# A change to a kernel

A Trainium2 kernel in Tile. Each change is traced through the code before it is run; then its result is given, and at the end why.

## The inputs

The reference program's inputs, by name, type and shape:

~~~text
x: float32 [3125, 256]
src: int32 [50000]
dst: int32 [50000]
edge_attr_64: float32 [50000, 64]
edge_type_16: int32 [50000]
edge_weight: float32 [50000]
edge_weight1: float32 [50000, 1]
node_type_100: int32 [3125]
node_vec1: float32 [3125, 1]
L0_gnn_weight: float32 [16, 256, 256]
L0_ffn_router_w: float32 [8, 256]
L0_ffn_w1: float32 [8, 256, 256]
L0_ffn_b1: float32 [8, 256]
L0_ffn_w2: float32 [8, 256, 256]
L0_ffn_b2: float32 [8, 256]
L1_gnn_embed_table: float32 [100, 256]
L1_gnn_W_dist: float32 [64, 256]
L1_gnn_b_dist: float32 [256]
L1_gnn_W_comb: float32 [512, 256]
L1_gnn_b_comb: float32 [256]
L1_ffn_attention_mask: float32 [8, 1, 1, 128]
L1_ffn_wr: float32 [256, 1]
L1_ffn_br: float32 [1]
L1_ffn_w1: float32 [256, 1024]
L1_ffn_b1: float32 [1024]
L1_ffn_w2: float32 [1024, 256]
L1_ffn_b2: float32 [256]
L2_gnn_W_self: float32 [256, 256]
L2_gnn_W_func: float32 [256, 256]
L2_gnn_W_att: float32 [1, 576]
L2_ffn_gate_w: float32 [256, 16]
L2_ffn_gate_b: float32 [16]
L2_ffn_w1: float32 [16, 256, 512]
L2_ffn_b1: float32 [16, 512]
L2_ffn_w2: float32 [16, 512, 256]
L2_ffn_b2: float32 [16, 256]
L2_ffn_gamma: float32 [256]
L2_ffn_beta: float32 [256]
L3_gnn_W_proj: float32 [256, 256]
L3_gnn_b_proj: float32 [256]
L3_gnn_W_l: float32 [256, 256]
L3_gnn_b_l: float32 [256]
L3_gnn_W_r: float32 [256, 256]
L3_gnn_gamma: float32 [256]
L3_gnn_beta: float32 [256]
L3_ffn_gamma: float32 [256]
L3_ffn_beta: float32 [256]
L3_ffn_Wr: float32 [256, 8]
L3_ffn_br: float32 [8]
L3_ffn_W1: float32 [8, 256, 512]
L3_ffn_b1: float32 [8, 512]
L3_ffn_W2: float32 [8, 512, 256]
L3_ffn_b2: float32 [8, 256]
~~~

## The kernel

This version passes the check below. Parts that the changes do not touch are left out, as marked.

~~~python
import math
from contextlib import ExitStack, contextmanager
import concourse.bass as bass
import concourse.tile as tile
from concourse import mybir
from concourse._compat import with_exitstack
from concourse.masks import make_identity
F32 = mybir.dt.float32
BF16 = mybir.dt.bfloat16
I32 = mybir.dt.int32
AF = mybir.ActivationFunctionType
OP = mybir.AluOpType
AX = mybir.AxisListType
PSUM = bass.MemoryType.PSUM
DRAM = bass.MemoryType.DRAM
EN = mybir.EngineType
P = 128
N = 3125
NT = 25
NP = NT * P
NV = N - (NT - 1) * P
D = 256
# ... lines 23 to 29 stand in the diff
LN_EPS = 1e-5
GB = 4
GR_BUFS = 9
ROWS = 24
W_BUFS = 2
GT = 5
# ... lines 36 to 39 left out
KB = -(-KEEP // P)
TN = P
TV = NV
NX = NP
NW = 392
NE = NW * P
NG = NW // 8
# ... lines 47 to 52 stand in the diff
    n = min(E, (t + n) * P * E / N)
    most = n + 6 * math.sqrt(n * (1 - n / E))
    return min(NG, math.ceil((most / P + 1) / 8) + 1)
DONE = [groups_before(t, n) for t, n in FLOWS]
LAST = [8 * g - 9 if g < NG else NW - 2 for g in DONE]
SEGS = [g - 1 if g < NG else NG for g in DONE]
# ... lines 59 to 61 left out
V_X, V_N, V_Q, V_M = 0, D, 2 * D, 2 * D + 2
# ... lines 63 to 69 left out
def places(n, chunk):
    return n * chunk[2] * chunk[3]
Q_SRC, Q_DST, Q_EW = range(3)
RW = 4
PERIOD = 2 * P * E // (N * P)
BG_EVERY, BG_FIRST, BG_THEN, BG_LAST, ZEROS = 2, 27, range(100, 116), 300, 150
@with_exitstack
def tile_gnn_ffn(ctx: ExitStack, tc: tile.TileContext, a: dict, out: bass.AP):
    nc = tc.nc
    per = ctx.enter_context(tc.tile_pool(name="per", bufs=1))
    small = ctx.enter_context(tc.tile_pool(name="small", bufs=2))
    dram = ctx.enter_context(tc.tile_pool(name="dram", bufs=1, space=DRAM))
    ctx.enter_context(nc.allow_non_contiguous_dma(reason="layouts of small operands"))
    banks = {}
    @contextmanager
    def psums(**bufs):
        with tc.tile_pool(name="psum", bufs=1, space=PSUM) as p:
            before = dict(banks)
            banks["pool"], banks["bufs"] = p, bufs
            yield
            banks.update(before)
    def ps(tag, shape):
        return banks["pool"].tile(shape, F32, name=tag, tag=tag, bufs=banks["bufs"][tag])
    flip = [0]
    def evac(dst, src):
        flip[0] ^= 1
        if flip[0]:
            nc.scalar.copy(dst, src)
        else:
            nc.vector.tensor_copy(dst, src)
    def bcast(src, n, pool, name):
        t = pool.tile([P, n], F32, name=name)
        nc.sync.dma_start(t, bass.AP(tensor=src.tensor, offset=src.offset, ap=[[0, P], [1, n]]))
        return t
    def words(t):
        return t.rearrange("q e -> (q e)").rearrange("(i o) -> i o", o=1)
    def gather(dst, table, idx):
        return nc.gpsimd.indirect_dma_start(
            out=dst, out_offset=None, in_=table, in_offset=bass.IndirectOffsetOnAxis(ap=idx, axis=0))
    def put(table, idx, src):
        return nc.gpsimd.indirect_dma_start(
            out=table, out_offset=bass.IndirectOffsetOnAxis(ap=idx, axis=0), in_=src, in_offset=None)
    def scatter(table, idx, src, group):
        st = put(table, idx, src)
        tc.declare_no_dep(st.ins, group=group, reason="each row has one place")
        tc.add_to_no_dep_group(group, st.ins)
    ident = per.tile([P, P], F32, name="ident")
    ones = per.tile([P, P], F32, name="ones")
    upper = per.tile([P, P], F32, name="upper")
    iota_f = per.tile([P, P], F32, name="iota_f")
    iota_p = per.tile([P, 1], F32, name="iota_p")
# ... lines 121 to 135 left out
    ews = per.tile([EP, ET], F32, name="ews")
    srcf = per.tile([EP, ET], F32, name="srcf")
    def flat(v):
        return v.rearrange("(p t) -> p t", p=EP)
    nc.gpsimd.memset(ones, 1.0)
    make_identity(nc, ident)
    nc.gpsimd.iota(iota_f, pattern=[[1, P]], base=0, channel_multiplier=0,
                   allow_small_or_imprecise_dtypes=True)
    nc.gpsimd.iota(iota_p, pattern=[[0, 1]], base=0, channel_multiplier=1,
                   allow_small_or_imprecise_dtypes=True)
    nc.gpsimd.affine_select(out=upper, in_=ones, compare_op=OP.is_gt, fill=0.0, base=0,
                            pattern=[[1, P]], channel_multiplier=-1)
# ... lines 148 to 151 left out
    nc.vector.tensor_single_scalar(valid, iota_p, float(NV), op=OP.is_lt)
    def rsq_steps(s, key, v, n, pool, pre="rs_", bufs=2):
        m = v.shape[0]
        ve = pool.tile([P, n], F32, name=f"{pre}v{n}", bufs=bufs)[:m]
        r = pool.tile([P, n], F32, name=f"{pre}r{n}", bufs=bufs)[:m]
        q = pool.tile([P, n], F32, name=f"{pre}q{n}", bufs=bufs)[:m]
        s[key] = r
        nc.vector.tensor_scalar_add(ve, v, LN_EPS)
        yield
        nc.vector.tensor_scalar(q.bitcast(I32), ve.bitcast(I32), 1, None, op0=OP.arith_shift_right)
        yield
        nc.vector.tensor_scalar(r.bitcast(I32), q.bitcast(I32), -1.0, float(0x5F3759DF), op0=OP.mult, op1=OP.add)
        yield
        for _ in range(3):
            nc.vector.scalar_tensor_tensor(q, r, -0.5, r, op0=OP.mult, op1=OP.mult)
            yield
            nc.vector.tensor_tensor(q, q, ve, op=OP.mult)
            yield
            nc.vector.scalar_tensor_tensor(r, q, 1.5, r, op0=OP.add, op1=OP.mult)
            yield
    def rsqrt(v, n, pool=small, bufs=2):
        s = {}
        for _ in rsq_steps(s, "r", v, n, pool, bufs=bufs):
            pass
        return s["r"]
    def ln(dst, src, n, gamma=None, beta=None):
        m = src.shape[0]
        st = small.tile([P, n, 6], F32, name=f"ln_st{n}")[:m]
        mv = small.tile([P, n, 2], F32, name=f"ln_mv{n}")[:m]
# ... lines 181 to 184 left out
        for t in range(n):
            nc.vector.tensor_scalar(dst[:, t, :], src[:, t, :], mv[:, t, 0:1], r[:, t : t + 1],
                                    op0=OP.subtract, op1=OP.mult)
            if gamma is not None:
                nc.vector.tensor_mul(dst[:, t, :], dst[:, t, :], gamma)
                nc.vector.tensor_add(dst[:, t, :], dst[:, t, :], beta)
    def groups(g):
        return [(t, min(g, NT - t)) for t in range(0, NT, g)]
    def transpose(dst, src, n, copy=evac):
        for k in range(2):
            pt = ps("tp", [P, n, P])
            for i in range(n):
                nc.tensor.transpose(pt[:, i, :], src[:, i, k * P : (k + 1) * P], ident)
            copy(dst[:, k, :].rearrange("p (i j) -> p i j", j=P), pt)
# ... lines 199 to 203 left out
    def top2_steps(lg, nt, n, pool, comb, res, pre=""):
        h = lg.shape[0]
        io = iota_f[:h, :n].unsqueeze(1).to_broadcast([h, nt, n])
        m = [pool.tile([P, nt], F32, name=f"{pre}t2_m{i}_{nt}")[:h] for i in range(2)]
        oh = [pool.tile([P, nt, n], F32, name=f"{pre}t2_o{i}_{nt}")[:h] for i in range(2)]
        w = pool.tile([P, nt, n], F32, name=f"{pre}t2_w_{nt}")[:h]
        ix = pool.tile([P, nt], F32, name=f"{pre}t2_ix_{nt}")[:h]
        def full(x):
            return x.unsqueeze(2).to_broadcast([h, nt, n])
        for i in range(2):
            nc.vector.tensor_reduce(m[i], lg, axis=AX.X, op=OP.max)
# ... lines 215 to 219 left out
            nc.vector.tensor_reduce(ix, w, axis=AX.X, op=OP.min)
            yield
            nc.vector.tensor_tensor(oh[i], io, full(ix), op=OP.is_equal)
            yield
            if i == 0:
                nc.vector.scalar_tensor_tensor(lg, oh[0], -BIG, lg, op0=OP.mult, op1=OP.add)
# ... lines 226 to 236 left out
        nc.vector.tensor_tensor(comb, oh[0], full(s), op=OP.mult)
        yield
        nc.vector.tensor_tensor(w, oh[1], full(d), op=OP.mult)
# ... lines 240 to 242 left out
        res["oh"], res["w"] = oh, (s, d)
    def top2(lg, nt, n, pool, comb):
        res = {}
        for _ in top2_steps(lg, nt, n, pool, comb, res):
            pass
        return res["oh"], res["w"]
    rec2 = dram.tile([E + P, 2], F32, name="rec2")
    dsr = dram.tile([EP + 1, ET], F32, name="dsr")
    tabt = dram.tile([NP * 16, 2 * D], F32, name="tabt")
    part0 = dram.tile([RB, D], F32, name="part0")
    part1 = dram.tile([FRONT + RB, D], F32, name="part1")
    tabr = dram.tile([NP, VW], F32, name="tabr")
    tab2 = dram.tile([NP, ZW], F32, name="tab2")
# ... lines 256 to 265 stand in the diff
        nc.vector.scalar_tensor_tensor(lof, hif, -128.0, dstf, op0=OP.mult, op1=OP.add)
        return hif, lof, dstf
    def onehots(eb, hif, lof, b):
        oh = eb.tile([EP, BT, 32], BF16, name="e_oh")
        ol = eb.tile([EP, BT, P], BF16, name="e_ol")
        s = slice(b * BT, (b + 1) * BT)
        nc.vector.tensor_tensor(oh, iota_f[:EP, :32].unsqueeze(1).to_broadcast([EP, BT, 32]),
                                hif[:, s].unsqueeze(2).to_broadcast([EP, BT, 32]), op=OP.is_equal)
        nc.vector.tensor_tensor(ol, iota_f[:EP, :].unsqueeze(1).to_broadcast([EP, BT, P]),
                                lof[:, s].unsqueeze(2).to_broadcast([EP, BT, P]), op=OP.is_equal)
        return oh, ol
    def before_nodes(pool, eb, hif, lof, pre):
        pc = ps("acc", [32, P])
        for b in range(ET // BT):
            oh, ol = onehots(eb, hif, lof, b)
            for i in range(BT):
                j = b * BT + i
                nc.tensor.matmul(pc, oh[:, i, :], ol[:, i, :], start=(j == 0), stop=(j == ET - 1))
        degr = pool.tile([32, P], F32, name=pre + "degr")
        deg = pool.tile([P, 32], F32, name=pre + "deg")
        beg = pool.tile([P, 32], F32, name=pre + "beg")
        tot = pool.tile([P, 32], F32, name=pre + "tot")
        run = pool.tile([P, 32], F32, name=pre + "run")
        nc.vector.tensor_copy(degr, pc)
        pt = ps("tp", [P, 32])
        nc.tensor.transpose(pt, degr, ident[:32, :32])
        nc.vector.tensor_copy(deg, pt)
        pb = ps("tp", [P, 2, 32])
        nc.tensor.matmul(pb[:, 0, :], upper, deg, start=True, stop=True)
        nc.tensor.matmul(pb[:, 1, :], ones, deg, start=True, stop=True)
        nc.vector.tensor_copy(tot, pb[:, 1, :])
        nc.vector.tensor_tensor_scan(run, ones[:, :32], tot, 0.0, op0=OP.mult, op1=OP.add)
        nc.vector.tensor_sub(run, run, tot)
        nc.vector.tensor_tensor(beg, run, pb[:, 0, :], op=OP.add)
        return beg
    w1st = ctx.enter_context(ExitStack())
    wb = w1st.enter_context(tc.tile_pool(name="wb", bufs=1))
# ... lines 303 to 305 left out
    wd = wb.tile([P, D], F32, name="w_d")
    bd = wb.tile([P, D], F32, name="w_bd")
    X0 = wb.tile([P, NT, D], F32, name="n_x")
    nrmW = wb.tile([P, NW], F32, name="e_nrm")
    codeW = wb.tile([P, NW], I32, name="e_code")
    dstW = wb.tile([P, NW], F32, name="e_dst")
# ... lines 312 to 328 stand in the diff
    def load_x(t, n):
        nc.sync.dma_start(X0[:, t : t + n, :], rows_of(a["x"], t, n))
    def load_rel(engine, k, r, n):
        engine.dma_start(wrel[:, k, r : r + n], a["L0_gnn_weight"][r : r + n, k * P : (k + 1) * P, :].rearrange("r p o -> p r o"))
# ... lines 333 to 354 stand in the diff
    def flat_row(i, n):
        return trow[i].rearrange("p t d -> p (t d)")[:, :n]
    def species(t):
# ... lines 358 to 443 stand in the diff
    def flatb():
        return bank().rearrange("p i d -> p (i d)")
    def tp(width):
        return flatb()[:, :width]
    class Search:
        def __init__(self, pool, bufs, m, node, begin, pre):
            self.pool, self.bufs, self.m, self.node, self.begin, self.pre = pool, bufs, m, node, begin, pre
            self.row = pool.tile([P, NT], F32, name=pre + "row")
            self.rowi = pool.tile([P, NT], I32, name=pre + "rowi")
            self.rows = {}
        def heads(self, t):
            junk = self.bufs.tile([P, EP], F32, name="q_heads")
            nc.vector.tensor_scalar(junk, first, self.node[:, t : t + 1], None, op0=OP.is_lt, op1=OP.add,
                                    accum_out=self.row[:, t : t + 1])
        def places(self, s):
            row = self.row[:, s]
            nc.vector.tensor_scalar(row, row, 1.0, None, op0=OP.max)
            nc.vector.tensor_copy(self.rowi[:, s], row)
            nc.vector.tensor_scalar(row, row, float(ET), -float(ET), op0=OP.mult, op1=OP.add)
        def fetch(self, t):
            self.rows[t] = self.bufs.tile([P, ET], F32, name="q_rows", bufs=3)
            gather(self.rows[t][: self.m], dsr, self.rowi[: self.m, t : t + 1])
        def count(self, t):
            r = self.rows.pop(t)
            m = self.m
            nc.vector.tensor_scalar(r[:m], r[:m], self.node[:m, t : t + 1], None, op0=OP.is_lt, op1=OP.add,
                                    accum_out=self.begin[:m, t : t + 1])
# ... lines 471 to 488 stand in the diff
        yield
    xn_of, xt_of = {}, {}
    def normed(t):
        r, b = scale.pop(t)
        xn_of[t] = pp.tile([P, D], F32, name="n_xn", bufs=2)
        nc.scalar.activation(xn_of[t], X0[:, t, :], AF.Identity, bias=b, scale=r)
    def flipped(t):
        xn = xn_of.pop(t)
        pt = bank()
        for k in range(2):
            nc.tensor.transpose(pt[:, 0, k * P : (k + 1) * P], xn[:, k * P : (k + 1) * P], ident)
        xt_of[t] = pp.tile([P, 2, P], F32, name="n_xt", bufs=2)
        nc.scalar.copy(xt_of[t].rearrange("p k c -> p (k c)"), pt[:, 0, :])
    tabv = tabt.rearrange("(n r) d -> n (r d)", r=16)
    stage = {}
    def chunk(c, pool):
        t, i = divmod(c, 8)
        if i % 2 == 0:
            o = stage[0] = pool.tile([P, 4, 2, D], F32, name="n_tst", bufs=4)
            e = trow[t // 5][:, t % 5, :].unsqueeze(1).to_broadcast([P, 4, D])
            if i % 4:
                nc.scalar.copy(o[:, :, 1, :], e)
            else:
                nc.vector.tensor_copy(o[:, :, 1, :], e)
        pt = ps("t", [P, 2, D])
        for k in range(2):
            nc.tensor.matmul(pt.rearrange("p r d -> p (r d)"), xt_of[t][:, k, :],
                             wrel[:, k, 2 * i : 2 * i + 2, :].rearrange("p r d -> p (r d)"), start=(k == 0), stop=(k == 1))
        o = i % 2 * 2
        nc.scalar.copy(stage[0][:, o : o + 2, 0, :], pt)
        if i % 2:
            nc.sync.dma_start(tabv[t * P : (t + 1) * P, (i - 1) * 4 * D : (i + 1) * 4 * D], stage[0].rearrange("p r h d -> p (r h d)"))
        if i == 1 and t + 1 < NT:
# ... lines 522 to 528 stand in the diff
        nc.sync.dma_start(dsr[1:, :], dstf)
        nc.sync.dma_start(dsr[:1, :], none)
        yield
        low = pp.tile([P, NW], I32, name="e_lowi")
        nc.vector.tensor_scalar(low, dstw, 31, None, op0=OP.bitwise_and)
        nc.vector.tensor_copy(lowW, low)
        yield
        lt = pp.tile([P, NW], F32, name="e_lt")
        ci = pp.tile([P, NW], I32, name="e_ci")
        nc.vector.tensor_single_scalar(lt, wgtw, CUTOFF, op=OP.is_lt)
        nc.vector.tensor_scalar(ci, wgtw, 1.0 / (2 * CUTOFF), None, op0=OP.mult)
        yield
        stt(cutW, ci, -2 * CUTOFF, wgtw, op0=OP.mult, op1=OP.add)
        nc.scalar.activation(cutW, cutW, AF.Abs)
        nc.scalar.activation(cutW, cutW, AF.Sin, bias=half_pi, scale=-math.pi / CUTOFF)
        yield
        nc.vector.tensor_scalar(cutW, cutW, 1.0, 0.5, op0=OP.add, op1=OP.mult)
        nc.vector.tensor_mul(cutW, cutW, lt)
        yield
        stt(codeW, srcw, 16.0, typw, op0=OP.mult, op1=OP.add)
        nc.vector.tensor_copy(dstW, dstw)
        yield
        nc.vector.tensor_copy(srcf, srci)
        pf = tp(EP)
        nc.tensor.transpose(pf, dstf[:, 0:1].to_broadcast([EP, P]), ident[:EP, :EP])
        nc.vector.tensor_copy(first, pf)
        yield
    def late_weights(pool, w):
        def loads(name, dst, src):
            w[name] = dst
            nc.sync.dma_start(dst, src)
# ... lines 560 to 562 left out
        def same(src, n):
            return bass.AP(tensor=src.tensor, offset=src.offset, ap=[[0, P], [1, n]])
# ... lines 565 to 577 left out
        for i in range(2):
            loads(f"aw{i}", pool.tile([P, D], F32, name=f"w_aw{i}", bufs=1), same(a["L2_gnn_W_att"][:, i * D : (i + 1) * D], D))
        loads("wr", pool.tile([P, D], F32, name="w_wr", bufs=1), same(a["L1_ffn_wr"], D))
        yield
    def first_zeros():
        nc.sync.dma_start(rec2[E:, :], zero[:, :2])
        for c in range(0, VW, ET):
            n = min(ET, VW - c)
# ... lines 586 to 588 left out
        for x, y in zip(xg2 + xg3, yg2 + yg3):
            w = y.shape[0] // P * D
            v = x[: y.shape[0], :].rearrange("(p r) d -> p (r d)", p=P)
            for c in range(0, w, ET):
                nc.sync.dma_start(v[:, c : min(w, c + ET)], zero[:, : min(w, c + ET) - c])
# ... lines 594 to 599 left out
    def all_edges(pt, ep):
        with tc.If(nc.values_load(bad_i[:1, :1], min_val=0, max_val=1) > 0):
            if True:
                iw = ep.tile([P, 2 * D], F32, name="at", bufs=1)[:, :NW]
                nc.gpsimd.iota(iw, pattern=[[1, NW]], base=0, channel_multiplier=0, allow_small_or_imprecise_dtypes=True)
                of = ep.tile([65, 1], F32, name="o_of")
                oi = ep.tile([65, 1], I32, name="o_oi")
                nc.vector.tensor_scalar(of, iota_p[:65], float(NE), None, op0=OP.mult)
                at = ep.tile([P, 1], F32, name="o_at")
                nc.vector.memset(at, 0.0)
                wd65 = ep.tile([P, D], F32, name="junk", bufs=1)[:65]
                nc.sync.dma_start(wd65[0:1, :], a["L1_gnn_b_dist"])
                nc.sync.dma_start(wd65[1:65, :], a["L1_gnn_W_dist"])
                codew = wb.tile([P, 4 * P], F32, name="f", bufs=F_BUFS)[:, :NW]
                nc.vector.tensor_copy(codew, codeW)
                sums = dram.tile([NP, 2 * D], F32, name="sums")
                v = sums.rearrange("(p r) d -> p (r d)", p=P)
                w = 2 * NT * D
                for c in range(0, w, ET):
                    nc.sync.dma_start(v[:, c : min(w, c + ET)], zero[:, : min(ET, w - c)])
                with tc.For_i(0, NW, 1):
                    col = ep.tile([P, 4], F32, name="o_col")
                    junk = ep.tile([P, NW], BF16, name="o_junk")
                    for i, v in enumerate((codew, dstW, nrmW, cutW)):
                        stt(junk, iw, at, v, op0=OP.is_equal, op1=OP.mult, accum_out=col[:, i : i + 1])
# ... lines 625 to 627 left out
                    ix = ep.tile([P, 4], I32, name="o_ix")
                    nc.vector.tensor_copy(ix[:, 1:2], col[:, 0:1])
                    nc.vector.tensor_copy(ix[:, 2:3], col[:, 1:2])
                    row = ep.tile([P, 2, D], F32, name="xn0", bufs=1)
                    xe = ep.tile([P, 2, D], F32, name="ag", bufs=1)
                    ft = ep.tile([65, P], F32, name="o_ft")
                    gather(row.rearrange("p i d -> p (i d)"), tabt, ix[:, 1:2])
                    gather(ft, words(a["attr_t"]), oi)
                    nc.tensor.matmul(pt[:, 0, :], ft, wd65, start=True, stop=True)
                    stt(xe[:, 0, :], pt[:, 0, :], col[:, 3:4], row[:, 1, :], op0=OP.mult, op1=OP.mult)
                    nc.vector.tensor_scalar(xe[:, 1, :], row[:, 0, :], col[:, 2:3], None, op0=OP.mult)
                    same = ep.tile([P, P], F32, name="o_same")
                    nc.tensor.transpose(pt[:, 0, :P], col[:, 1:2].to_broadcast([P, P]), ident)
                    nc.vector.tensor_scalar(same, pt[:, 0, :P], col[:, 1:2], None, op0=OP.is_equal)
                    nc.tensor.matmul(pt.rearrange("p i d -> p (i d)"), same, xe.rearrange("p i d -> p (i d)"), start=True, stop=True)
                    old = ep.tile([P, 2, D], F32, name="xn2", bufs=1)
                    gather(old.rearrange("p i d -> p (i d)"), sums, ix[:, 2:3])
                    nc.vector.tensor_add(old, old, pt)
                    put(sums, ix[:, 2:3], old.rearrange("p i d -> p (i d)"))
                for t in range(NT):
                    old = ep.tile([P, 2, D], F32, name="xn2", bufs=1)
                    nc.sync.dma_start(old.rearrange("p i d -> p (i d)"), sums[t * P : (t + 1) * P, :])
# ... lines 650 to 672 stand in the diff
        with tc.tile_pool(name="eb", bufs=2) as eb, psums(agg=1, pw=2, w=5):
            stage_two(eb, sh, (step for part in (by_degree(sh, w), records(sh)) for step in part), late_weights(sh, w), w)
    def stage_two(eb, sh, bg, loads, w):
        pairs = NW // 2
        rows, feats, hots, biased, bodies = {}, {}, {}, [], (part0, part1[FRONT:, :])
        def fetch_rows(k):
# ... lines 679 to 683 left out
        def fetch_feats(g):
            if g < NG:
                feats[g] = wb.tile([P, 4 * P], F32, name="f", bufs=F_BUFS)
                nc.sync.dma_start(feats[g], a["attr_2"][:, 4 * P * g : 4 * P * (g + 1)])
        def make_hots(g):
            if g < NG:
                s = hots[g] = [sh.tile([P, 8, 32], F32, name=f"s{i}", bufs=2) for i in range(2)]
                c = slice(8 * g, 8 * g + 8)
                nc.vector.tensor_tensor(s[1], iota_f[:, :32].unsqueeze(1).to_broadcast([P, 8, 32]),
                                        lowW[:, c].unsqueeze(2).to_broadcast([P, 8, 32]), op=OP.is_equal)
                for i, by in enumerate((nrmW, cutW)):
                    nc.vector.tensor_tensor(s[i], s[1], by[:, c].unsqueeze(2).to_broadcast([P, 8, 32]), op=OP.mult)
        def bias():
            for _ in range(2):
                pw = ps("pw", [P, 2, D])
                nc.scalar.copy(pw, bd.unsqueeze(1).to_broadcast([P, 2, D]))
                biased.append(pw)
        def four(k):
            f = feats[k // 4]
            for h in range(2):
                for b in range(2):
                    o, half = (k % 4 + h) * P, slice(64 * b, 64 * b + 64)
                    nc.tensor.matmul(biased[b][:, h, :], f[half, o : o + P], wd[half, :], start=False,
                                     stop=True, skip_group_check=True)
# ... lines 708 to 710 left out
        def add_up(g, i):
            s, pa = hots[g][i], ps("agg", [P, 2, D])
            part = bodies[i][g * SEG : (g + 1) * SEG, :]
            past = bodies[i][(g - 1) * SEG : g * SEG, :]
            for h in range(2):
                for j in range(4):
                    nc.tensor.matmul(pa[32 * j : 32 * j + 32, h, :], s[:, 2 * j + h, :],
                                     rows[4 * g + 2 * (j // 2) + h][:, j % 2, i * D : (i + 1) * D], start=True,
                                     stop=True, skip_group_check=True)
            o = sh.tile([P, 2 * D], F32, name="p_out", bufs=3)
            nc.scalar.copy(o, pa.rearrange("p h d -> p (h d)"))
            v = part.rearrange("(l w) d -> l w d", w=9)
# ... lines 723 to 734 left out
        def load_p(q, i):
            part = (part0, part1)[i][: FRONT * i + SEGS[q] * SEG, :]
# ... lines 737 to 745 left out
        def norm_steps(q, src, pre, put_):
# ... lines 747 to 749 left out
            mv = eb.tile([P, 2, 2], F32, name=pre + "mv", bufs=1)[:h]
# ... lines 751 to 758 left out
            nm = eb.tile([P, 2], F32, name=pre + "nm", bufs=1)[:h, :n]
# ... lines 760 to 835 left out
        def combine(q):
# ... lines 837 to 845 left out
            at = eb.tile([P, 2, 2 * P], F32, name="at", bufs=1)
# ... lines 847 to 877 left out
            for i in range(n):
                junk = eb.tile([P, D], F32, name="junk", bufs=1)
                t = FLOWS[q][0] + i
                hh = rows_in(t)
                stt(junk[:hh], v[:hh, i, V_M:], 1.0, w["wr"][:hh], op0=OP.mult, op1=OP.mult,
                    accum_out=wt[:hh, t : t + 1])
# ... lines 884 to 908 left out
        class Flow:
# ... lines 910 to 912 left out
            def step(self, slot, older, fast):
# ... lines 914 to 984 left out
        for _ in bg:
            pass
        for _ in zeros_:
            pass
    begI_of, kept = [], {}
    def ranks(sh):
        node = wb.tile([P, NT], F32, name="k_node")
        nc.vector.tensor_scalar(node, iota_f[:, :NT], float(P), iota_p, op0=OP.mult, op1=OP.add)
        beg = wb.tile([P, NT + 1], F32, name="k_beg")
# ... lines 994 to 1022 left out
        cnt = wb.tile([P, 4], F32, name="p_cnt")
# ... lines 1024 to 1050 left out
        nc.tensor.matmul(pk, ones, cnt, start=True, stop=True)
        bad = wb.tile([P, 1], F32, name="p_bad")
        good = wb.tile([P, 1], F32, name="p_good")
        nc.vector.tensor_reduce(bad, pk, axis=AX.X, op=OP.max)
# ... lines 1055 to 1076 left out
        kept.update(node=node, deg=deg, beg=beg)
    def degrees(sh):
        deg = kept["deg"]
        key = wb.tile([P, NT], F32, name="k_key")
        nc.vector.tensor_scalar(key, deg, 127.0, -1.0, op0=OP.min, op1=OP.mult)
        nc.vector.tensor_scalar_add(key, key, 127.0)
        def chosen(t, sh):
            s = sh.tile([P, P], F32, name="k_sel")
            nc.vector.tensor_scalar(s, iota_f, key[:, t : t + 1], None, op0=OP.is_equal)
            return s
        cum = wb.tile([P, P], F32, name="k_cum")
        nc.vector.memset(cum, 0.0)
        for t in range(NT):
            nc.vector.tensor_add(cum, cum, chosen(t, sh))
            if t % 2:
                yield
        pk = tp(P)
        nc.tensor.matmul(pk, ones, cum, start=True, stop=True)
        tot = wb.tile([P, P], F32, name="k_tot")
        base = wb.tile([P, P], F32, name="k_base")
        nc.vector.tensor_copy(tot, pk)
        nc.vector.tensor_tensor_scan(base, ones, tot, 0.0, op0=OP.mult, op1=OP.add)
        nc.vector.tensor_sub(base, base, tot)
        prev = wb.tile([P, P], F32, name="k_prev")
        nc.vector.memset(prev, 0.0)
        nc.vector.tensor_copy(prev[:1, :], base[:1, :])
        yield
        kept.update(prev=prev, chosen=chosen)
    def by_degree(sh, w):
        node, deg, beg = kept["node"], kept["deg"], kept["beg"]
# ... lines 1107 to 1117 left out
        for i in range(2):
            for k in range(2):
                junk = sh.tile([P, D], F32, name="w_junk", bufs=1)
# ... lines 1121 to 1145 left out
        for t0 in range(0, NT, 5):
# ... lines 1147 to 1160 left out
    def scores():
        pool = kept["pool"]
        a3 = bcast(a["L2_gnn_W_att"][:, 2 * D :], 64, wb, "b_a3")
        attr = a["edge_attr_64"].rearrange("(p t) d -> p t d", p=EP)
        rect = kept["rect"] = wb.tile([EP, ET, 2], F32, name="b_rect")
        nc.vector.tensor_copy(rect[:, :, 0], srcf)
        ats = {}
        def part(b):
            if b < ET:
                ats[b] = pool.tile([EP, AB, 64], F32, name="b_at", bufs=AHEAD + 1)
                for p in (slice(0, EP // 16 * 16), slice(EP // 16 * 16, EP)):
                    nc.sync.dma_start(ats[b][p], attr[p, b : b + AB, :])
        for b in range(0, AHEAD * AB, AB):
            part(b)
            if b % (2 * AB):
                yield
        for b in range(0, ET, AB):
            old = ats.pop(b)
            nc.vector.tensor_tensor(old, old, a3[:EP].unsqueeze(1).to_broadcast([EP, AB, 64]), op=OP.mult)
            nc.vector.tensor_reduce(rect[:, b : b + AB, 1], old, axis=AX.X, op=OP.add)
            part(b + AHEAD * AB)
            yield
    def records(sh):
# ... lines 1184 to 1212 left out
        nc.vector.tensor_reduce(mx, mo, axis=AX.X, op=OP.max)
# ... lines 1214 to 1226 left out
        at = pool.tile([P, NT], F32, name="rb_at")
# ... lines 1228 to 1242 left out
    with tc.tile_pool(name="f1", bufs=1) as fp, tc.tile_pool(name="f1b", bufs=2) as fb, psums(mm=3, y=3, tp=2):
# ... lines 1244 to 1252 left out
            pt = ps("tp", [P, n])
# ... lines 1254 to 1256 left out
        junk = fp.tile([P, NT], F32, name="f_junk")
# ... lines 1258 to 1261 left out
        nc.vector.tensor_scalar(junk, wtb, 0.0, None, op0=OP.is_ge, op1=OP.add, accum_out=c1)
# ... lines 1263 to 1267 left out
        nc.gpsimd.iota(digit, pattern=[[1, 16]], base=0, channel_multiplier=0)
        thr = fp.tile([P, 1], I32, name="f_thr")
        for sh in range(28, -1, -4):
# ... lines 1271 to 1276 left out
            cnt = fp.tile([P, 16], F32, name="f_cnt")
# ... lines 1278 to 1281 left out
            nc.vector.tensor_scalar(pick16[:, :n], total(cnt[:, :n], n, "f_t"), kk, None, op0=OP.is_ge, op1=OP.add,
                                    accum_out=c1)
# ... lines 1284 to 1298 left out
        with tc.If(tie > 0):
            with tc.tile_pool(name="f1t", bufs=1) as tp_:
                row = tp_.tile([P, NX], F32, name="f_row")
# ... lines 1302 to 1309 left out
                    pt = ps("tp", [P, P])
                    nc.tensor.transpose(pt, wtb[:, t : t + 1].to_broadcast([P, P]), ident)
                    nc.vector.tensor_copy(row[:, t * TN : (t + 1) * TN], pt[:, :TN])
                for t in range(NT):
                    w_ = wtb[:, t : t + 1]
                    nc.vector.tensor_scalar(less, row[:, :N], w_, None, op0=OP.is_gt, op1=OP.add,
                                            accum_out=cn[:, t, 0:1])
# ... lines 1317 to 1323 left out
        pm = ps("tp", [P, 2, NT])
# ... lines 1325 to 1332 left out
        hii = fp.tile([P, NT], I32, name="f_hii")
        hi = fp.tile([P, NT], F32, name="f_hi")
        nc.vector.tensor_copy(hii, inc)
        nc.vector.tensor_scalar(hii, hii, 7, None, op0=OP.arith_shift_right)
# ... lines 1337 to 1342 left out
        oh = fp.tile([P, NT, KB], F32, name="f_oh")
# ... lines 1344 to 1346 left out
        nc.vector.tensor_tensor(oh, oh, pick.unsqueeze(2).to_broadcast([P, NT, KB]), op=OP.mult)
# ... lines 1348 to 1365 left out
                ph = ps("mm", [P, n * P])
# ... lines 1367 to 1407 left out
    XX = np_.tile([P, NT, V_Q + 2], F32, name="XX")
    X, XN = XX[:, :, V_X : V_X + D], XX[:, :, V_N : V_N + D]
    ACC = np_.tile([P, NT, D], F32, name="ACC")
    xi = np_.tile([P, NT], I32, name="xi")
    def turned(dst, src, scale=None, bias=None):
        m = src.shape[0]
        pt = ps("tp", [P, 512])[:, : 2 * P].rearrange("p (k c) -> p k c", k=2)
# ... lines 1415 to 1443 left out
    class Plan:
# ... lines 1445 to 1461 left out
        def run(self, until=None, rings=()):
            while self.chains:
# ... lines 1464 to 1466 left out
                for c in self.chains:
                    engines, us, needs = c[3]
# ... lines 1469 to 1478 left out
                start, _, engine, c = min((b for b in best if b[0] <= first + 0.05), key=lambda b: (b[3][0], b[3][1], b[0], b[1]))
# ... lines 1480 to 1497 left out
    def turned_steps(TP, dst, src, f, us, scale=None, bias=None, which=("ACT",)):
# ... lines 1499 to 1501 left out
        pt = ps("tp", [P, 512])[:, : 2 * P].rearrange("p (k c) -> p k c", k=2)
# ... lines 1503 to 1508 left out
                (nc.vector.tensor_copy if plan[0].on == "DVE" else nc.scalar.copy)(dst, pt[:, :, :m])
# ... lines 1510 to 1518 left out
    def norm_steps(dst, src, n, pool, pre, ready, twice=False, which=("ACT",)):
        st = pool.tile([P, GT, 6], F32, name=pre + "st", bufs=1)
        mv = pool.tile([P, GT, 2], F32, name=pre + "mv", bufs=1)
        nm = pool.tile([P, GT], F32, name=pre + "nm", bufs=1)
# ... lines 1523 to 1553 left out
                xf = yield from turned_steps(R["tp"], xt, src[:, i, :], ready[i], us, *args, **kw)
# ... lines 1555 to 1568 left out
    class Experts:
        def __init__(self, key, n, act, chunks, pool, xg, yg, scale=None, bias=None):
# ... lines 1571 to 1588 left out
            self.pos = pool.tile([P, 2, NT], I32, name="ro_pos")
# ... lines 1590 to 1603 left out
        def route(self, c, t0, g, lg, f, residual, R, pre="ro_"):
# ... lines 1605 to 1611 left out
            oh, wts = res["oh"], res["w"]
# ... lines 1613 to 1638 left out
            mx, q, pf = small_("mx", [1]), small_("q", [2, GT])[:, :, :g], small_("pf", [2, GT])[:, :, :g]
# ... lines 1640 to 1681 left out
                pt = ps("tp", [P, 512])[:n, :P]
# ... lines 1683 to 1730 left out
        def run(self, c, R):
            pool, (_, _, m, k) = self.pool, self.chunks[c]
            cols = m * k
# ... lines 1734 to 1742 left out
                    pt = ps("tp", [P, 512])
# ... lines 1744 to 1765 left out
                    ph = ps("mm", [P, 512])[:, :cols]
# ... lines 1767 to 1792 left out
        def rest(self, tiles):
            n, pool = self.n, self.pool
            pt = ps("tp", [P, 512])
# ... lines 1796 to 1801 left out
            with tc.If(nc.values_load(ovi[:1, :1], min_val=0, max_val=1) > 0):
                ec = pool.tile([P, 1], F32, name="ro_ec")
                nc.vector.memset(ec, 0.0)
                with tc.For_i(0, n, 1):
                    row = pool.tile([P, 1], I32, name="ro_row")
# ... lines 1807 to 1820 left out
                            ph = ps("mm", [P, 512])[:, :P]
# ... lines 1822 to 1848 left out
    with tc.tile_pool(name="g2", bufs=2) as gp, \
            tc.tile_pool(name="w2", bufs=1) as wp, psums(tp=2, mm=2, y=1, u=2, pu=1):
# ... lines 1851 to 1922 left out
        def attend():
            for t in order2:
# ... lines 1925 to 1927 left out
                f = yield from turned_steps(R["tp"], xt, xn, xin[t], 0.36)
# ... lines 1929 to 1937 left out
                nm = gp.tile([P, 1], F32, name="g_nm")
# ... lines 1939 to 1984 left out
        def table3(tiles, pre, before, after):
            yield None, 0.0, (before,)
            t0, g = tiles[0], len(tiles)
# ... lines 1988 to 2001 left out
                f = yield from turned_steps(R["tp"], xt, XN[:, t, :], ready[i], 0.36, which=("ACT", "DVE"))
# ... lines 2003 to 2018 left out
        with tc.manual_schedule(engines={EN.PE, EN.DVE, EN.Activation, EN.Pool, EN.SP}):
# ... lines 2020 to 2039 left out
    with tc.tile_pool(name="w3", bufs=1) as wp:
# ... lines 2041 to 2047 left out
        with tc.tile_pool(name="g3", bufs=2) as gp, psums(tp=3, mm=4):
# ... lines 2049 to 2083 left out
                        py = ps("mm", [P, P])
# ... lines 2085 to 2092 left out
        mv = wp.tile([P, 2, 2], F32, name="c_mv")
# ... lines 2094 to 2097 left out
        nm = wp.tile([P, 2], F32, name="c_nm")
        stt(nm, mv[:, :, 0], -1.0, ga, op0=OP.mult, op1=OP.mult)
        nc.vector.tensor_add(be, be, nm)
        with tc.tile_pool(name="f3", bufs=1) as fp, psums(tp=2, mm=2, y=2, u=2):
# ... lines 2102 to 2213 left out
~~~

## The check

Each version is built for the chip and then run in the instruction-level simulator with its race detector on. The run must end, and the outputs must be finite and agree with the reference within bounds. A version can fail by a data race, a semaphore race, a deadlock, NaN or inf, wrong values, a read of memory that it has not written, or a refusal by the build. The simulator fills memory that was never written with NaN and refuses most reads of bytes that still belong to an earlier tile. Tile gives a tile its slot at its first write; tiles of one tag take their slots in the order in which the code first writes them, while other ready work may be reordered; a deadlock over slots is found when the kernel is built.

## Change 1, to the kernel above

~~~diff
--- before.py
+++ after.py
@@ -23,7 +23,7 @@
 E = 50000
 EP = 125
 ET = 400
-BT = 8
+BT = 4
 CUTOFF = 5.0
 BIG = 1e30
 LOWEST = -3.4e38
@@ -47,6 +47,7 @@
 SEG = 32 * 9
 RB = NG * SEG
 FRONT = NP + P
+LEAD = 16
 G_PAIRS, F_BUFS = 9, 4
 FLOWS = [(0, 1)] + [(t, 2) for t in range(1, NT, 2)]
 def groups_before(t, n):
@@ -256,10 +257,10 @@
     xg2, yg2, xg3, yg3 = ([dram.tile([places(n, c) + (k[0] == "x") * 2 * P * (c[1] - c[0]), D], F32, name=f"{k}_{i}") for i, c in enumerate(ch)]
                           for k, n, ch in (("xg2", 16, CH2), ("yg2", 16, CH2), ("xg3", 8, CH3), ("yg3", 8, CH3)))
     def split(pool, dsti, pre):
-        hii = pool.tile([EP, ET], I32, name=pre + "hii")
-        hif = pool.tile([EP, ET], F32, name=pre + "hif")
-        lof = pool.tile([EP, ET], F32, name=pre + "lof")
-        dstf = pool.tile([EP, ET], F32, name=pre + "dstf")
+        hii = wb.tile([P, 4 * P], F32, name="f", bufs=F_BUFS)[:EP, :ET].bitcast(I32)
+        hif = wb.tile([P, 4 * P], F32, name="f", bufs=F_BUFS)[:EP, :ET]
+        lof = wb.tile([P, 4 * P], F32, name="f", bufs=F_BUFS)[:EP, :ET]
+        dstf = wb.tile([P, 4 * P], F32, name="f", bufs=F_BUFS)[:EP, :ET]
         nc.vector.tensor_scalar(hii, dsti, 7, None, op0=OP.arith_shift_right)
         nc.vector.tensor_copy(hif, hii)
         nc.vector.tensor_copy(dstf, dsti)
@@ -312,17 +313,10 @@
     lowW = wb.tile([P, NW], F32, name="e_low")
     cutW = wb.tile([P, NW], F32, name="e_cut")
     unsorted = wb.tile([P, 1], F32, name="unsorted")
+    order = ExitStack()
+    order.enter_context(tc.manual_schedule(engines={EN.PE, EN.DVE, EN.Activation, EN.Pool, EN.SP}))
     prest = w1st.enter_context(ExitStack())
     pp = prest.enter_context(tc.tile_pool(name="pre", bufs=1))
-    dsti = pp.tile([EP, ET], I32, name="dsti")
-    nc.sync.dma_start(dsti, flat(a["dst"]))
-    d1 = pp.tile([EP, ET], I32, name="fl_d1")
-    nc.sync.dma_start(d1, flat(a["dst_n"]))
-    junk = pp.tile([EP, ET], F32, name="fl_junk")
-    cnt = pp.tile([EP, 1], F32, name="fl_cnt")
-    uns_i = wb.tile([1, 1], I32, name="uns_i")
-    zi = pp.tile([P, NT], I32, name="l_z")
-    nc.scalar.dma_start(zi, a["node_type_100"])
     def rows_of(table, t, n):
         return table[t * P : (t + n) * P, :].rearrange("(t p) d -> p t d", p=P)
     nc.gpsimd.memset(X0[:, NT - 1, :], 0.0)
@@ -333,22 +327,32 @@
     def loaded(t, src):
         nc.sync.dma_start(t, src)
         return t
-    load_x(0, 5)
-    for r, n in ((0, 4), (4, 12)):
+    zi = pp.tile([P, NT], I32, name="l_z")
+    nc.scalar.dma_start(zi, a["node_type_100"])
+    load_x(0, 1)
+    for r, n in ((0, 2), (2, 14)):
         load_rel(nc.sync, 0, r, n)
         load_rel(nc.scalar, 1, r, n)
-    srci = loaded(pp.tile([EP, ET], I32, name="e_srci"), flat(a["src"]))
+        if r == 0:
+            load_x(1, 4)
+    dsti, d1, srci = (loaded(pp.tile([EP, ET], I32, name=n), flat(a[k]))
+                      for n, k in (("dsti", "dst"), ("fl_d1", "dst_n"), ("e_srci", "src")))
+    uns_i = wb.tile([1, 1], I32, name="uns_i")
     onceW = pp.tile([P, 4, NW], I32, name="e_once")
     typw, dstw, wgtw, srcw = onceW[:, 0, :], onceW[:, 1, :], onceW[:, 2, :].bitcast(F32), onceW[:, 3, :]
     def later_loads():
         load_x(5, 10)
+        yield
         loaded(nrmW, a["keep_w"])
         loaded(onceW.rearrange("p q w -> p (q w)"), a["once_w"])
+        yield
         load_x(15, 9)
         loaded(X0[:TV, NT - 1, :], a["x"][(NT - 1) * P :, :])
+        yield
         for i in range(2):
             loaded(wd[64 * i : 64 * i + 64, :], a["L1_gnn_W_dist"])
         loaded(bd, bass.AP(tensor=a["L1_gnn_b_dist"].tensor, offset=a["L1_gnn_b_dist"].offset, ap=[[0, P], [1, D]]))
+        yield
     none = pp.tile([1, ET], F32, name="e_none")
     nc.gpsimd.memset(none, -1.0)
     trow = [pp.tile([P, 5, D], F32, name=f"n_row{i}") for i in range(5)]
@@ -358,86 +362,87 @@
         gather(trow[t // 5][:, t % 5, :], a["L1_gnn_embed_table"], zi[:, t : t + 1])
     for t in range(5):
         species(t)
-    with psums(tp=1):
+    def order_test():
+        junk = wb.tile([P, 4 * P], F32, name="f", bufs=F_BUFS)[:EP, :ET]
+        cnt = pp.tile([EP, 1], F32, name="fl_cnt")
         nc.vector.scalar_tensor_tensor(junk, dsti, 0.0, d1, op0=OP.add, op1=OP.is_gt, accum_out=cnt)
-        pf = ps("tp", [P, 1])
+        pf = tp(1)
         nc.tensor.matmul(pf, ones[:EP, :], cnt, start=True, stop=True)
         nc.vector.tensor_scalar(unsorted, pf, 1.0, None, op0=OP.min)
         nc.vector.tensor_copy(uns_i, unsorted[:1, :])
-    uns = nc.values_load(uns_i[:1, :1], min_val=0, max_val=1)
-    with tc.If(uns > 0):
-        rec = dram.tile([E, RW], F32, name="rec")
-        with tc.tile_pool(name="srt", bufs=1) as ep, tc.tile_pool(name="srt2", bufs=2) as eb, \
-                psums(acc=1, mm=2, tp=1):
-            cols = ep.tile([EP, ET, RW], F32, name="s_cols")
-            lower = ep.tile([P, P], F32, name="lower")
-            nc.gpsimd.affine_select(out=lower, in_=ones, compare_op=OP.is_gt, fill=0.0, base=0,
-                                    pattern=[[-1, P]], channel_multiplier=1)
-            for v, q in ((srci, Q_SRC), (dsti, Q_DST)):
-                nc.vector.tensor_copy(cols[:, :, q], v)
-            for q in (Q_EW, RW - 1):
-                nc.vector.memset(cols[:, :, q], 0.0)
-            a3 = bcast(a["L2_gnn_W_att"][:, 2 * D :], 64, ep, "s_a3")
-            hif, lof, dstf = split(ep, dsti, "s_")
-            beg = before_nodes(ep, eb, hif, lof, "s_")
-            pt = ps("tp", [32, P])
-            nc.tensor.transpose(pt, beg, ident)
-            begr = ep.tile([32, P], F32, name="s_begr")
-            nc.vector.tensor_copy(begr, pt)
-            pc = ps("acc", [32, P])
-            cnt = eb.tile([32, P], F32, name="s_cnt")
-            nc.tensor.matmul(pc, ident[:32, :32], begr, start=True, stop=False, skip_group_check=True)
-            nc.scalar.copy(cnt, pc)
-            dstt = a["dst_t"]
-            attr = a["edge_attr_64"].rearrange("(p t) d -> p t d", p=EP)
-            for b in range(ET // BT):
-                s = slice(b * BT, (b + 1) * BT)
-                n = BT * EP
-                row = flat_row(1 + b % 2, n).bitcast(I32)
-                nc.sync.dma_start(row, bass.AP(tensor=dstt.tensor, offset=dstt.offset + b * n, ap=[[0, P], [1, n]]))
-                rhi = flat_row(3, n)[:32].bitcast(I32)
-                nc.vector.tensor_scalar(rhi, row[:32], 7, None, op0=OP.arith_shift_right)
-                oht = flat_row(4, n)[:32]
-                nc.vector.tensor_scalar(oht, rhi, iota_p[:32], None, op0=OP.is_equal)
-                oh, ol = onehots(eb, hif, lof, b)
-                before = eb.tile([EP, 2, BT], F32, name="s_before")
-                junk = eb.tile([EP, P], F32, name="s_junk")
-                for i in range(BT):
-                    j = b * BT + i
-                    e = slice(i * EP, (i + 1) * EP)
-                    pg = ps("mm", [EP, P])
-                    nc.tensor.matmul(pg, oht[:, e], cnt, start=True, stop=True)
-                    nc.vector.scalar_tensor_tensor(junk, iota_f[:EP, :], lof[:, j : j + 1], pg, op0=OP.is_equal,
-                                                   op1=OP.mult, accum_out=before[:, 0, i : i + 1])
-                    nc.vector.scalar_tensor_tensor(junk[:, :EP], row[:EP, e], dstf[:, j : j + 1], lower[:EP, :EP],
-                                                   op0=OP.is_equal, op1=OP.mult, accum_out=before[:, 1, i : i + 1])
-                    if j < ET - 1:
-                        nc.tensor.matmul(pc, oh[:, i, :], ol[:, i, :], start=False, stop=False,
-                                         skip_group_check=True)
-                        cnt = eb.tile([32, P], F32, name="s_cnt")
-                        nc.scalar.copy(cnt, pc)
-                pos = eb.tile([EP, BT], I32, name="s_pos")
-                nc.vector.tensor_tensor(pos, before[:, 0, :], before[:, 1, :], op=OP.add)
-                r = eb.tile([EP, BT, RW], F32, name="s_rec")
-                at = eb.tile([EP, BT, 64], F32, name="s_attr")
-                prod = eb.tile([EP, BT, 64], F32, name="s_prod", bufs=1)
-                nc.sync.dma_start(at, attr[:, s, :])
-                nc.vector.tensor_tensor(prod, at, a3[:EP].unsqueeze(1).to_broadcast([EP, BT, 64]), op=OP.mult)
-                nc.vector.tensor_copy(r, cols[:, s, :])
-                nc.vector.tensor_reduce(r[:, :, Q_EW], prod, axis=AX.X, op=OP.add)
-                for i in range(BT):
-                    scatter(rec, pos[:, i : i + 1], r[:, i, :], "records")
-            isrt = cols.rearrange("p t w -> p (t w)").rearrange("p (w t) -> p w t", w=RW)
-            recv = rec.rearrange("(p t) w -> p t w", p=EP)
-            for b in range(ET // BT):
-                s = slice(b * BT, (b + 1) * BT)
-                r = eb.tile([EP, BT, RW], F32, name="s_back")
-                nc.sync.dma_start(r, recv[:, s, :])
-                nc.vector.tensor_copy(isrt[:, :, s].rearrange("p q t -> p t q"), r)
-            for v, q in ((srci, Q_SRC), (dsti, Q_DST), (ews, Q_EW)):
-                nc.vector.tensor_copy(v, isrt[:, q, :])
-    order = ExitStack()
-    order.enter_context(tc.manual_schedule(engines={EN.PE, EN.DVE, EN.Activation, EN.Pool, EN.SP}))
+    def sort_edges():
+        uns = nc.values_load(uns_i[:1, :1], min_val=0, max_val=1)
+        with tc.If(uns > 0):
+            rec = dram.tile([E, RW], F32, name="rec")
+            with tc.tile_pool(name="srt", bufs=1) as ep, tc.tile_pool(name="srt2", bufs=2) as eb, \
+                    psums(acc=1, mm=1, tp=1):
+                cols = ep.tile([EP, ET, RW], F32, name="s_cols")
+                lower = ep.tile([P, P], F32, name="lower")
+                nc.gpsimd.affine_select(out=lower, in_=ones, compare_op=OP.is_gt, fill=0.0, base=0,
+                                        pattern=[[-1, P]], channel_multiplier=1)
+                for v, q in ((srci, Q_SRC), (dsti, Q_DST)):
+                    nc.vector.tensor_copy(cols[:, :, q], v)
+                for q in (Q_EW, RW - 1):
+                    nc.vector.memset(cols[:, :, q], 0.0)
+                a3 = bcast(a["L2_gnn_W_att"][:, 2 * D :], 64, ep, "s_a3")
+                hif, lof, dstf = split(ep, dsti, "s_")
+                beg = before_nodes(ep, eb, hif, lof, "s_")
+                pt = ps("tp", [32, P])
+                nc.tensor.transpose(pt, beg, ident)
+                begr = ep.tile([32, P], F32, name="s_begr")
+                nc.vector.tensor_copy(begr, pt)
+                pc = ps("acc", [32, P])
+                cnt = eb.tile([32, P], F32, name="s_cnt")
+                nc.tensor.matmul(pc, ident[:32, :32], begr, start=True, stop=False, skip_group_check=True)
+                nc.scalar.copy(cnt, pc)
+                dstt = a["dst_t"]
+                attr = a["edge_attr_64"].rearrange("(p t) d -> p t d", p=EP)
+                for b in range(ET // BT):
+                    s = slice(b * BT, (b + 1) * BT)
+                    n = BT * EP
+                    row = flat_row(1 + b % 2, n).bitcast(I32)
+                    nc.sync.dma_start(row, bass.AP(tensor=dstt.tensor, offset=dstt.offset + b * n, ap=[[0, P], [1, n]]))
+                    rhi = flat_row(3, n)[:32].bitcast(I32)
+                    nc.vector.tensor_scalar(rhi, row[:32], 7, None, op0=OP.arith_shift_right)
+                    oht = flat_row(4, n)[:32]
+                    nc.vector.tensor_scalar(oht, rhi, iota_p[:32], None, op0=OP.is_equal)
+                    oh, ol = onehots(eb, hif, lof, b)
+                    before = eb.tile([EP, 2, BT], F32, name="s_before")
+                    junk = eb.tile([EP, P], F32, name="s_junk")
+                    for i in range(BT):
+                        j = b * BT + i
+                        e = slice(i * EP, (i + 1) * EP)
+                        pg = ps("mm", [EP, P])
+                        nc.tensor.matmul(pg, oht[:, e], cnt, start=True, stop=True)
+                        nc.vector.scalar_tensor_tensor(junk, iota_f[:EP, :], lof[:, j : j + 1], pg, op0=OP.is_equal,
+                                                       op1=OP.mult, accum_out=before[:, 0, i : i + 1])
+                        nc.vector.scalar_tensor_tensor(junk[:, :EP], row[:EP, e], dstf[:, j : j + 1], lower[:EP, :EP],
+                                                       op0=OP.is_equal, op1=OP.mult, accum_out=before[:, 1, i : i + 1])
+                        if j < ET - 1:
+                            nc.tensor.matmul(pc, oh[:, i, :], ol[:, i, :], start=False, stop=False,
+                                             skip_group_check=True)
+                            cnt = eb.tile([32, P], F32, name="s_cnt")
+                            nc.scalar.copy(cnt, pc)
+                    pos = eb.tile([EP, BT], I32, name="s_pos")
+                    nc.vector.tensor_tensor(pos, before[:, 0, :], before[:, 1, :], op=OP.add)
+                    r = eb.tile([EP, BT, RW], F32, name="s_rec")
+                    at = eb.tile([EP, BT, 64], F32, name="s_attr")
+                    prod = eb.tile([EP, BT, 64], F32, name="s_prod", bufs=1)
+                    nc.sync.dma_start(at, attr[:, s, :])
+                    nc.vector.tensor_tensor(prod, at, a3[:EP].unsqueeze(1).to_broadcast([EP, BT, 64]), op=OP.mult)
+                    nc.vector.tensor_copy(r, cols[:, s, :])
+                    nc.vector.tensor_reduce(r[:, :, Q_EW], prod, axis=AX.X, op=OP.add)
+                    for i in range(BT):
+                        put(rec, pos[:, i : i + 1], r[:, i, :])
+                isrt = cols.rearrange("p t w -> p (t w)").rearrange("p (w t) -> p w t", w=RW)
+                recv = rec.rearrange("(p t) w -> p t w", p=EP)
+                for b in range(ET // BT):
+                    s = slice(b * BT, (b + 1) * BT)
+                    r = eb.tile([EP, BT, RW], F32, name="s_back")
+                    nc.sync.dma_start(r, recv[:, s, :])
+                    nc.vector.tensor_copy(isrt[:, :, s].rearrange("p q t -> p t q"), r)
+                for v, q in ((srci, Q_SRC), (dsti, Q_DST), (ews, Q_EW)):
+                    nc.vector.tensor_copy(v, isrt[:, q, :])
     first = wb.tile([P, EP], F32, name="first")
     def bank():
         return ps("w", [P, 2, D])
@@ -471,18 +476,17 @@
             nc.vector.tensor_add(self.begin[:m, t : t + 1], self.begin[:m, t : t + 1], self.row[:m, t : t + 1])
     mv = wb.tile([P, NT, 2], F32, name="n_mv")
     scale = {}
-    def norm_group(i):
-        t0, t1 = 5 * i, 5 * i + 5
+    def norm_group(t0, t1):
         for t in range(t0, t1):
             st = wb.tile([P, 6], F32, name="n_st", bufs=2)
             nc.vector.bn_stats(st, X0[:, t, :])
             nc.vector.bn_aggr(mv[:, t, :], st)
             yield
         rs = {}
-        for k, _ in enumerate(rsq_steps(rs, "r", mv[:, t0:t1, 1], 5, wb, "n_", 5)):
+        for k, _ in enumerate(rsq_steps(rs, "r", mv[:, t0:t1, 1], t1 - t0, wb, "n_", 5)):
             if k % 4 == 3:
                 yield
-        nm = wb.tile([P, 5], F32, name="n_nm", bufs=5)
+        nm = wb.tile([P, 5], F32, name="n_nm", bufs=6)[:, : t1 - t0]
         stt(nm, mv[:, t0:t1, 0], -1.0, rs["r"], op0=OP.mult, op1=OP.mult)
         for t in range(t0, t1):
             scale[t] = rs["r"][:, t - t0 : t - t0 + 1], nm[:, t - t0 : t - t0 + 1]
@@ -522,7 +526,7 @@
             normed(t + 1)
         if i == 5 and t + 1 < NT:
             flipped(t + 1)
-    norms = (step for i in range(5) for step in norm_group(i))
+    norms = (step for t in ((0, 1), (1, 5), (5, 10), (10, 15), (15, 20), (20, 25)) for step in norm_group(*t))
     def fields():
         dstf = pp.tile([EP, ET], F32, name="e_dstf")
         nc.vector.tensor_copy(dstf, dsti)
@@ -650,23 +654,32 @@
                     nc.sync.dma_start(part1[t * P : (t + 1) * P, :], old[:, 0, :])
                     nc.vector.tensor_add(X0[:, t, :], X0[:, t, :], old[:, 1, :])
     def stage_one():
-        later_loads()
-        for t in range(5, NT):
-            species(t)
-        for _ in range(9):
-            next(norms)
-        bg = None
-        with tc.tile_pool(name="ea", bufs=1) as ea, psums(t=4, w=3):
-            kept["pool"] = ea
-            bg = (step for part in (fields(), ranks(ea), degrees(ea), scores()) for step in part)
+        later = later_loads()
+        with psums(t=3, w=2):
+            for _ in range(5):
+                next(norms)
             normed(0)
             flipped(0)
-            for c in range(8 * NT):
-                chunk(c, ea)
-                next(norms, None)
-                if c >= 6:
+            for c in range(LEAD):
+                chunk(c, pp)
+                if c % 2:
+                    next(later, None)
+                for _ in range(1 if c else 8):
+                    next(norms, None)
+                if c == 9:
+                    order_test()
+            assert next(later, None) is None
+            sort_edges()
+            for t in range(5, NT):
+                species(t)
+            with tc.tile_pool(name="ea", bufs=1) as ea:
+                kept["pool"] = ea
+                bg = (step for part in (fields(), ranks(ea), degrees(ea), scores()) for step in part)
+                for c in range(LEAD, 8 * NT):
+                    chunk(c, pp)
+                    next(norms, None)
                     next(bg, None)
-            assert next(bg, None) is None
+                assert next(bg, None) is None
         prest.close()
         sh = w1st.enter_context(tc.tile_pool(name="sh", bufs=2))
         w = {}
~~~

### Trace

1. The hunks in order.
- `BT` goes from 8 to 4. This halves `e_oh`, `e_ol`, `s_attr`, `s_prod` and sets `n = BT * EP` to 500.
- `LEAD = 16` is new.
- `split` takes its four tiles from tag `f` in `wb`, `F_BUFS = 4`.
- `manual_schedule` opens earlier, and the loads of `dsti`, `d1`, `zi` move down.
- Loads are reordered: `load_x(0, 1)`, `load_x(1, 4)`, `wrel` in runs (0, 2) and (2, 14). `later_loads` becomes a generator with 4 yields.
- `order_test` and `sort_edges` become functions: `junk` on tag `f`, `pf = tp(1)` on tag `w`, inner `psums(acc=1, mm=1, tp=1)`, `put` in place of `scatter`.
- `norm_group(t0, t1)` takes a range, and `n_nm` has `bufs=6`.
- `norms` has six groups.
- `stage_one` uses `psums(t=3, w=2)`, stages `n_tst` in `pp`, and calls `sort_edges` after 16 chunks.

2. Is `scale[0]` set before `normed(0)`? `rsq_steps` yields 3 + 3 × 3 = 12 times, and `k % 4 == 3` passes at k = 3, 7, 11. A group of g tiles yields g + 3 + 1 times. The old count of 9 for g = 5 agrees. Group (0, 1) takes 5 steps, and `for _ in range(5)` gives exactly those.

3. Do later tiles find their scale? `normed(t + 1)` runs inside chunk c = 8t + 1, before that trip's `next(norms)`.
- After c = 0, 5 + 8 = 13 steps are done. Group (1, 5) ends at step 13, so `normed(1)` at c = 1 finds `scale[1]`.
- After chunk c, 13 + c steps are done. Groups end at 22, 31, 40, 49, that is c = 9, 18, 27, 36.
- `normed(5)` is at c = 33 and `normed(20)` at c = 153, both later.

4. Is `X0` loaded before `bn_stats` reads it in trace order?
- Tile 5 is read at step 14, c = 1, where `next(later, None)` comes first and issues `load_x(5, 10)`.
- Tiles 10 to 14 belong to the same load.
- Tile 15 is read at step 32, c = 19, after `load_x(15, 9)` at c = 5. Tile 24 is loaded in that same step.
- `later` advances at c = 1, 3, 5, 7 and is exhausted at 9. An exhausted generator gives the default None, so the assert holds.

5. Slots of the norm tiles. `n_nm` has six groups and six slots. The `rsq` tags of `r` are `n_r1`, `n_r4`, `n_r5`, and the last has four users against `bufs` 5; those of `ve` and `q` have the same counts. No slot waits on a later reader.

6. Does `bg` finish? It now gets c = 16 to 199, 184 steps, where it had 194. The assert is satisfied by any bare yield. Unfinished steps would leave data unwritten, but the lengths of `ranks` and `scores` depend on lines left out, so the count cannot be formed.

7. PSUM banks. Tag `t` is [P, 2, D] fp32, 2048 bytes, one bank, times 3. Tag `w` is the same size, times 2. The inner pool adds `acc`, `mm`, `tp` with one bank each; `pb` [P, 2, 32] is 256 bytes. The sum is 3 + 2 + 3 = 8, and the Trainium skill page "PSUM — Partial Sum Buffer" gives 8 banks per partition. It fits exactly. With `mm=1`, each `pg` is read by one `scalar_tensor_tensor` before the next `pg` is written, so the single slot recycles. `acc` passes from the `pc` of `before_nodes`, read into `degr`, to the second `pc`. `psums` restores `banks` on exit through `banks.update(before)`, so later chunks get `t` and `w` back.

8. `order_test` at c = 9. `tp(1)` is one column of a `w` tile, written by a matmul with `start=True` and read by `tensor_scalar` at once. `flipped` uses `w` at c = 5 and 13 and frees it with its copy. `dsti` and `d1` are loaded before `stage_one`. `junk` has one write and no reader, so its `f` slot frees. `uns_i` is written here and read by `values_load` in `sort_edges`, seven chunks later.

9. Can tag `f` deadlock in `split`? First writes come in the order `hii`, `hif`, `dstf`, `lof`. That is four tiles for four slots, with `junk` released before. Each view is 400 of 512 columns on 125 partitions. `hii` dies after the copy to `hif`, and the others die with the branch. `feats` and `codew` take the tag only in stage two. All four fit together.

10. Does the sort branch overwrite live species rows? `flat_row` writes `trow[1]`, `trow[2]`, `trow[3]`, `trow[4]`, 500 of 1280 columns.
- Chunks 0 to 15 have t = 0, 1 and read `trow[0]`, filled by `species(0..4)`.
- `species(5..24)` now follows `sort_edges()`, so it refills `trow[1..4]` after the scratch use.
- The first read of `trow[1]` is at c = 40.
The order holds whether or not the branch is taken.

11. `BT = 4` in the loops. ET // BT = 100 blocks, and j runs to 399 = ET − 1, so `stop` is met in `before_nodes`. The last `dst_t` read starts at 99 × 500 = 49500 and ends at 50000 = E. Any use of `BT` in the lines left out is not visible.

12. `put` in place of `scatter`. The removed lines declared the 400 indirect writes to `rec` independent. Without the declaration the writes to one DRAM tile are tracked as write-after-write and ordered, and the `s_back` loads follow them. This adds ordering and removes none.

13. State crossing the `If`. `xt_of[2]` is written at c = 13 and read from c = 16; it lives in `pp`, which encloses the branch. `stage[0]` is completed and stored at the odd trip c = 15. `fields` reads `dsti`, `srci` after `sort_edges`, and `onceW` loaded at c = 3. `wrel` runs cover 0 to 15, and chunk 0 reads only 0:2.

14. SBUF. `n_tst` is 4 × 2 × 256 × 4 = 8192 bytes, times 4 = 32 KiB, and it is now live during the sort. Against that, `split` gives up 6400 bytes, `fl_junk` 1600, and the halved tiles about 2560 + 2048 + 1024. `s_cols` stays at 6400. The `ea` pool opens only after the sort pools close, and its peak is unchanged since `n_tst` only moved from `ea` to `pp`. The total cannot be formed from the printed lines.

15. The `If` and its `For`-free body now sit inside `manual_schedule`. How that combination is built is not traced here. Every slot traced above frees in program order, which a fixed order needs.

16. Weighing. No printed line gives a certain fault. What stays open is a build refusal over SBUF space in the sort phase or over the `If` under `manual_schedule`, then the shortened `bg` count. The riskiest new access is the scratch use of `trow[1..4]` in mid-stage, closed by `species(t)` for `range(5, NT)` standing after `sort_edges()`. The forecast is a pass, with a build refusal as the next most likely result.

Verdict before the run: it passes the check (chance of passing: 66 in 100).

### Result

The version passed the check.

## Why change 1 passed

A near version read memory that it had not written, or went out of bounds:

~~~text
RuntimeError: Attempt to read data for sbuf tensor n_x_123 (id: 31) accessed memory that's uninitialized
~~~

From that version to this one:

~~~diff
--- before.py
+++ after.py
@@ -434,5 +434,5 @@
                     nc.vector.tensor_reduce(r[:, :, Q_EW], prod, axis=AX.X, op=OP.add)
                     for i in range(BT):
-                        scatter(rec, pos[:, i : i + 1], r[:, i, :], "records")
+                        put(rec, pos[:, i : i + 1], r[:, i, :])
                 isrt = cols.rearrange("p t w -> p (t w)").rearrange("p (w t) -> p w t", w=RW)
                 recv = rec.rearrange("(p t) w -> p t w", p=EP)
@@ -663,8 +663,8 @@
             for c in range(LEAD):
                 chunk(c, pp)
+                if c % 2:
+                    next(later, None)
                 for _ in range(1 if c else 8):
                     next(norms, None)
-                if c % 2:
-                    next(later, None)
                 if c == 9:
                     order_test()
~~~

The tightest place is the order in which two generators advance inside the `LEAD` loop. Group (0, 1) of `norms` takes 5 steps and group (1, 5) takes 8, so 13 steps are done after c = 0. Step 14 falls at c = 1 and is the first of group (5, 10): `nc.vector.bn_stats(st, X0[:, t, :])` with t = 5. Before that trip only `load_x(0, 1)`, `load_x(1, 4)` and the `memset` of the last tile have written `X0`, as far as the printed lines show. Tile 5 comes from `load_x(5, 10)`, the first step of `later_loads`, also at c = 1.

In the passing version `next(later, None)` stands above `next(norms, None)`, so the load is traced before the read and the read depends on it. In the near version the two were swapped, so the read was traced before any write to those columns. The message names `n_x_123`, the tile `X0`, as uninitialized; it does not name the instruction, but in the printed lines this `bn_stats` is the only read of `X0` that the swap puts ahead of its load. The other hunk, `scatter` against `put`, concerns the writes to `rec` in `sort_edges` and does not touch `X0`.

The rule comes from the code and the message: dependencies follow the order in which Python issues the instructions, so a region's write must be issued before its first read. The original kernel was protected because `later_loads()` ran whole at the top of `stage_one`.

The trace in hindsight. The forecast was right. Step 4 decided it: tile 5 is read at step 14, c = 1, after `next(later, None)` issues `load_x(5, 10)`. Step 16 nevertheless ranked the scratch use of `trow[1..4]` as the riskiest access. Step 14 is approximate, not false, in "halved tiles about 2560 + 2048 + 1024": it omits `s_rec`, `s_back`, `s_before` and `s_pos`, another 352 bytes per partition, for 5984 in all before padding. Step 14 is false as written in saying that the peak of `ea` is unchanged: `ea` loses the 32 KiB of `n_tst`, which `pp` gains. Step 8 miscounts in "seven chunks later": `order_test` follows chunk 9 and `sort_edges` follows chunk 15, six chunks later. The pass settles the doubts of steps 14 and 15, since the build accepted the space and the `If` under `manual_schedule`, and of step 6 for the checked inputs. Steps 6, 11 and 14 rested on left-out lines; step 15 rested on builder behaviour that was not traced. The chip is not run.

To carry over. When loads are turned into a generator that is stepped in the same loop as its consumers, count both generators trip by trip. For each slice, check that the `next` issuing the load stands before the `next` issuing the first read, including within a single trip.
